# A change to a kernel

A Trainium2 kernel in raw Bass. Each change is traced through the code before it is run; then its result is given, and at the end why.

## The inputs

From the reference program:

~~~python
kernel_name = 'mk_seq_preln_d1_jaxref_r4_5ad24f'
_drawn_inputs = setup_inputs
def setup_inputs(seed: int=0):
    np.random.seed(seed)
    _w = jnp.asarray
    def _L0_attn_setup():
        import jax, jax.numpy as jnp
        import numpy as np
        EMB = 256
        HEADS = 16
        key = jax.random.key(seed)
        ks = jax.random.split(key, 6)
        s = 1.0 / np.sqrt(EMB)
        x = jax.random.normal(ks[0], (2, 512, EMB), dtype=jnp.float32)
        Wk = jax.random.normal(ks[1], (EMB, EMB), dtype=jnp.float32) * s
        Wq = jax.random.normal(ks[2], (EMB, EMB), dtype=jnp.float32) * s
        Wv = jax.random.normal(ks[3], (EMB, EMB), dtype=jnp.float32) * s
        Wo = jax.random.normal(ks[4], (EMB, EMB), dtype=jnp.float32) * s
        bo = jax.random.normal(ks[5], (EMB,), dtype=jnp.float32) * s
        return {'x': x, 'Wk': Wk, 'Wq': Wq, 'Wv': Wv, 'Wo': Wo, 'bo': bo}
    _L0_attn_in = _L0_attn_setup()
    def _L0_ffn_setup():
        import jax, jax.numpy as jnp
        import numpy as np
        B, T, D = (4, 512, 256)
        H, DH, E, SEL = (8, 64, 5, 2)
        def _topk_mask(logits, k):
            _, idx = jax.lax.top_k(logits, k)
            return jnp.sum(jax.nn.one_hot(idx, logits.shape[-1], dtype=logits.dtype), axis=-2)
        key = jax.random.key(seed)
        ks = jax.random.split(key, 7)
        s = 0.02
        x = jax.random.normal(ks[0], (B, T, D), dtype=jnp.float32)
        Wq = jax.random.normal(ks[1], (D, H * DH), dtype=jnp.float32) * s
        Wk = jax.random.normal(ks[2], (D, H * DH), dtype=jnp.float32) * s
        Ws = jax.random.normal(ks[3], (D, H * E), dtype=jnp.float32) * s
        Wd = jax.random.normal(ks[4], (D, H * E), dtype=jnp.float32) * s
        Wv = jax.random.normal(ks[5], (E, D, DH), dtype=jnp.float32) * s
        Wo = jax.random.normal(ks[6], (E, DH, D), dtype=jnp.float32) * s
        return {'x': x, 'Wq': Wq, 'Wk': Wk, 'Ws': Ws, 'Wd': Wd, 'Wv': Wv, 'Wo': Wo}
    _L0_ffn_in = _L0_ffn_setup()
    _d = {'L0_attn_x': _L0_attn_in['x'], 'L0_attn_Wk': _L0_attn_in['Wk'], 'L0_attn_Wq': _L0_attn_in['Wq'], 'L0_attn_Wv': _L0_attn_in['Wv'], 'L0_attn_Wo': _L0_attn_in['Wo'], 'L0_attn_bo': _L0_attn_in['bo'], 'L0_ffn_Wq': _L0_ffn_in['Wq'], 'L0_ffn_Wk': _L0_ffn_in['Wk'], 'L0_ffn_Ws': _L0_ffn_in['Ws'], 'L0_ffn_Wd': _L0_ffn_in['Wd'], 'L0_ffn_Wv': _L0_ffn_in['Wv'], 'L0_ffn_Wo': _L0_ffn_in['Wo']}
    _x0 = _d['L0_attn_x']
    _d['L0_attn_x'] = jax.random.normal(jax.random.fold_in(jax.random.key(seed), 1), (32, 512, 256), dtype=_x0.dtype)
    del _x0
    return _d
def setup_inputs(seed=0):
    import zlib
    import numpy as np
    out = dict(_drawn_inputs(seed))
    spreads = {}
    factors = {'L0_attn_Wk': 2.908,
     'L0_attn_Wq': 2.859,
     'L0_ffn_Wq': 8.0,
     'L0_ffn_Wk': 8.0,
     'L0_ffn_Ws': 6.204,
     'L0_ffn_Wd': 5.668,
     'L0_ffn_Wv': 2.857,
     'L0_ffn_Wo': 2.765}
    for name, (base, spread) in spreads.items():
        noise = np.random.default_rng([zlib.crc32(name.encode()), seed]).standard_normal(out[name].shape)
        drawn = base * np.exp(spread * noise) if base else spread * noise
        out[name] = jnp.asarray(drawn.astype(out[name].dtype))
    for name, factor in factors.items():
        out[name] = (out[name] * factor).astype(out[name].dtype)
    return out
~~~

## The kernel

This version passes the check below. Parts that the changes do not touch are left out, as marked.

~~~python
from contextlib import ExitStack
import numpy as np
import concourse.bass as bass
from concourse import mybir
NB, T, D = 32, 512, 256
F32, BF, F32R = mybir.dt.float32, mybir.dt.bfloat16, mybir.dt.float32r
ALU, ACT, AX = mybir.AluOpType, mybir.ActivationFunctionType, mybir.AxisListType
A_FROM, E_FROM, V_FROM = 0, 6, 7
F_FROM, X_FROM, U_FROM = 30, 35, 36
MIX, MIX_MORE = (33, 37, 40, 43), (34, 38, 42, 43)
PERIOD, FIRST, BEYOND = 16, -20, 64
SPLIT = 12
PLACE = {
    "front": [(28, 1), (29, 1), (32, 1), (33, 1), (34, 2), (37, 1), (40, 1), (40, 2)],
    "tx": [(-16, 2), (-15, 2)],
    "tn": [(26, 2), (26, 2)],
    "pj": [(-14, 1), (-13, 1), (-12, 1), (-11, 2)],
    "v": [(-12, 2), (-10, 2), (-7, 2), (-4, 2)],
    "wo": [(23, 0), (23, 1), (23, 2)],
    "gates": [(29, 2), (30, 1), (30, 2), (31, 1)],
    "fo": [(57, 1), (58, 1)],
    "tu": [(54, 1), (54, 1), (54, 2)],
    "sums": [(39, 1), (43, 1), (47, 0), (51, 0)],
    "tro": [(39 + 4 * p, 2) for p in range(4)],
    "mx": [(4 + 4 * j, 1) for j in range(4)],
    "fmx": [(34, 1), (37, 2), (41, 2), (45, 2)],
}
HOLD = {"mx": 0.5, "fmx": 0.5}
def banks():
    order = sorted((r % PERIOD, s, list(PLACE).index(name), i)
                   for name, places in PLACE.items() for i, (r, s) in enumerate(places))
    free, chosen = [0, 0], {}
    for turn in range(2):
        for r, s, kind, i in order:
            name = list(PLACE)[kind]
            now = 2 * (r + PERIOD * turn) + s
            if name == "fo":
                free = [max(free[0], free[1], now) + 1] * 2
                continue
            k = min((0, 1), key=lambda k: (max(free[k], now), free[k]))
            free[k] = max(free[k], now) + HOLD.get(name, 1)
            chosen[name, i] = k
    return chosen
BANK = banks()
CHUNKS = ((0, 1), (2,), (3,))
THREE = ((0, 0), (1, 0), (0, 1))
class Waits:
    def __init__(self, e):
        self.e, self.seen = e, {}
    def wait_ge(self, sem, value):
        if value > self.seen.get(sem, 0):
            self.e.wait_ge(sem, value)
            self.seen[sem] = value
class Count(dict):
    def __missing__(self, key):
        return 0
    def up(self, key):
        self[key] += 1
        return self[key]
def program(nc, t):
    nb = t["nb"]
    ctx = ExitStack()
    with ctx:
        def sb(name, shape, dt=F32):
            return ctx.enter_context(nc.sbuf_tensor("s_" + name, shape, dt))
        def sem(name):
            return ctx.enter_context(nc.semaphore("m_" + name))
        def dram(name, shape, dt):
            return nc.dram_tensor("w_" + name, shape, dt, kind="Internal").ap()
        ident = sb("ident", [128, 128])
        ones = sb("ones", [128, 2, 32])
        sel = sb("sel", [128, 128], F32R)
        wq = sb("wq", [128, 2, 256])
        wk = sb("wk", [128, 2, 256])
        wv = sb("wv", [128, 2, 256])
        wo = sb("wo", [128, 2, 256])
        bo = sb("bo", [128, 256])
        fq = sb("fq", [128, 2, 2, 512], F32R)
        fk = sb("fk", [128, 2, 2, 512], F32R)
        fg = sb("fg", [128, 2, 2, 400], F32R)
        fo = sb("fo", [128, 5, 256])
        nhalf = sb("nhalf", [128, 4])
        xn = sb("xn", [128, 4, 256])
        xa = sb("xa", [128, 3, 4, 256])
        xt = sb("xt", [128, 2, 512])
        st = sb("st", [128, 2, 4, 6])
        mv = sb("mv", [128, 2, 4, 2])
        ve = sb("ve", [128, 2, 4])
        rs = sb("rs", [128, 2, 4])
        nm = sb("nm", [128, 2, 4])
        pt = sb("pt", [128, 2, 512], F32R)
        qs = sb("qs", [128, 8, 512], F32R)
        ks = sb("ks", [128, 8, 512], F32R)
        v32 = sb("v32", [128, 2, 4, 16, 17])
        mxa = sb("mxa", [128, 2, 16])
        mrow = sb("mrow", [16, 128], F32R)
        pa = sb("pa", [128, 3, 1024])
        t1 = sb("t1", [128, 512])
        rca = sb("rca", [128, 16])
        comb = sb("comb", [128, 512])
        ont = sb("ont", [128, 2, 512])
        xf = sb("xf", [128, 2, 2, 512], F32R)
        xg = sb("xg", [128, 4, 400])
        base = sb("base", [128, 64, 5])
        cmp = sb("cmp", [128, 4, 64, 4], BF)
        rank = sb("rank", [128, 64, 5])
        mask = sb("mask", [128, 2, 4, 2, 8, 5], BF)
        sg = sb("sg", [128, 4, 8, 5])
        wvx = sb("wvx", [128, 4, 8, 5])
        vh = sb("vh", [128, 4, 4, 64])
        ff = sb("ff", [128, 3, 2, 512])
        fh = sb("fh", [128, 2, 2, 512], F32R)
        mxf = sb("mxf", [128, 2, 8])
        frow = sb("frow", [8, 128], F32R)
        shift = sb("shift", [128, 2, 512], F32R)
        pf = sb("pf", [128, 3, 1024])
        acc = sb("acc", [128, 2, 512])
        osb = sb("osb", [128, 512])
        ts = sb("ts", [128, 128])
        rcf = sb("rcf", [128, 4, 2])
        w2 = sb("w2", [128, 4, 2, 5])
        pu = sb("pu", [128, 640])
        uu = sb("uu", [128, 5, 4, 64])
        ut = sb("ut", [128, 10, 128])
        ots = sb("ots", [128, 4, 128])
        pmax = ctx.enter_context(nc.psum_tensor("pmax", [128, 1024], F32))
        pexp = ctx.enter_context(nc.psum_tensor("pexp", [128, 1024], F32))
        oa = ctx.enter_context(nc.psum_tensor("oa", [128, 512], F32))
        of = ctx.enter_context(nc.psum_tensor("of", [128, 512], F32))
        bank = [ctx.enter_context(nc.psum_tensor(f"bank{i}", [128, 512], F32)) for i in range(2)]
        parts = dram("parts", [2, 2, 2, 2, 128, 512], F32)
        rows_a = dram("rows_a", [2, 16, 128], F32)
        rows_f = dram("rows_f", [2, 8, 128], F32)
        m = {n: sem(n) for n in (
            "w_ident w_wq w_wk w_wv w_wo w_bo w_fq w_fk w_fg w_fo x xr0 xr1 xr2 out pw0 pw1 pi0 pi1 mw mr fw fr "
            "tpx tpn pj am mt av ae apv wo fg fj fm ft fe fpv sm tro tu fo "
            "whi xt hi ml vev exa na nf xf xg sgx fhi ff mfr exf osb ots ut "
            "wlo xfl v vea nma vef nmf lo mxa ta comb ont resa mask cmp sgr lv lu mxf w2 resf init st "
            "ginit rsa rsf xb fv sum um ua ranked wvx").split()}
        def at(q, r):
            d = q - r
            return d // PERIOD if d % PERIOD == 0 and 0 <= d < PERIOD * nb else None
        def within(q, first, n):
            for k in range(n):
                if (b := at(q, first + k)) is not None:
                    return b, k
            return None, 0
        def due(q, s, name, i):
            r, slot = PLACE[name][i]
            return at(q, r) if slot == s else None
        def spot(name, i):
            r, slot = PLACE[name][i]
            return r + slot // 2
        ours = 4 * max(nb - 2, 0) + (2 if nb > 1 else 0)
        mixed, last = {}, 0
        for pair in range(ours, 4 * nb):
            for u in range(2):
                last += 2 if pair % 4 or u else 1
                mixed[pair, u] = last
        def wait_values(w, pair):
            if pair < ours:
                w.wait_ge(m["fv"], 9 * (pair + 1))
            else:
                w.wait_ge(m["lv"], 9 * (pair - ours + 1))
        def wait_products(w, pair):
            if pair < ours:
                w.wait_ge(m["um"], 4 * (pair + 1))
            else:
                w.wait_ge(m["lu"], mixed[pair, 1] - 1)
        def two_parts(b, k4):
            return fh[:, 0, :, :] if b == 0 and k4 % 2 else pt[:, :, :]
        def rows(b):
            return xa[:, b % 3, :, :]
        triples = range(FIRST, PERIOD * (nb - 1) + BEYOND)
        late = PERIOD * (nb - 1) + V_FROM + 16
        def sync_program(e):
            w = Waits(e)
            def load(b):
                if b:
                    w.wait_ge(m["tpx"], 2 * b)
                if b >= 3:
                    w.wait_ge(m["tpn"], 2 * (b - 2))
                e.dma_start(xn[:, :, :], t["x"][b].rearrange("(c p) n -> p c n", p=128)).then_inc(m["x"], 16)
            def load_again(b):
                if b >= 3:
                    w.wait_ge(m["out"], 16 * (b - 2))
                e.dma_start(rows(b), t["x"][b].rearrange("(c p) n -> p c n", p=128)).then_inc(m[f"xr{b % 3}"], 16)
            def store(b):
                w.wait_ge(m["resf"], 4 * (b + 1))
                if b:
                    w.wait_ge(m["out"], 16 * b)
                e.dma_start(t["out"][b].rearrange("(c p) n -> p c n", p=128), rows(b)).then_inc(m["out"], 16)
            def parts_out(b, k4):
                k = 4 * b + k4
                c, z = divmod(k4, 2)
                w.wait_ge(m["lo"], k + 1)
                if k >= 2:
                    w.wait_ge(m[f"pw{z}"], 16 * (k // 2))
                if b >= 2:
                    w.wait_ge(m[f"pi{c}"], 128 * (b - 1))
                e.dma_start(parts[b % 2, c, z].rearrange("s p n -> p s n"),
                            two_parts(b, k4).bitcast(F32)).then_inc(m[f"pw{z}"], 16)
            def parts_in(b, c, z):
                w.wait_ge(m[f"pw{z}"], 16 * (2 * b + c + 1))
                w.wait_ge(m["ginit"], 3)
                if b:
                    w.wait_ge(m["ae"], 32 * (b - 1) + 16 * c + 16)
                src = parts[b % 2, c, z].rearrange("s (d i g) n -> g (s d) i n", i=4, g=2)
                dst = (qs, ks)[z]
                for g in range(2):
                    both, high = ((0, 32), (16, 0))[z]
                    e.dma_start(dst[64 * g + both:64 * g + both + 32, 4 * c:4 * c + 4, :].bitcast(F32),
                                src[g]).then_inc(m[f"pi{c}"], 16)
                    e.dma_start(dst[64 * g + high:64 * g + high + 16, 4 * c:4 * c + 4, :].bitcast(F32),
                                src[g, 0:16]).then_inc(m[f"pi{c}"], 16)
            def maxima_out(b, j):
                k = 4 * b + j
                w.wait_ge(m["ml"], k + 1)
                if k:
                    w.wait_ge(m["mw"], 16 * k)
                if k >= 2:
                    w.wait_ge(m["mr"], 32 * (k - 1))
                e.dma_start(rows_a[k % 2], mrow[:, :].bitcast(F32)).then_inc(m["mw"], 16)
            def maxima_in(b, j):
                k = 4 * b + j
                w.wait_ge(m["mw"], 16 * (k + 1))
                if k:
                    w.wait_ge(m["mr"], 32 * k)
                if b:
                    w.wait_ge(m["ae"], 32 * (b - 1) + 8 * j + 8)
                src = rows_a[k % 2].rearrange("(g i c) n -> g i (c n)", g=2, i=2)
                for g in range(2):
                    e.dma_start(qs[64 * g + 48:64 * g + 49, 2 * j:2 * j + 2, :].bitcast(F32),
                                src[g:g + 1]).then_inc(m["mr"], 16)
            def expert_maxima_out(b, p):
                pair = 4 * b + p
                w.wait_ge(m["mfr"], pair + 1)
                if pair:
                    w.wait_ge(m["fw"], 16 * pair)
                if pair >= 2:
                    w.wait_ge(m["fr"], 32 * (pair - 1))
                e.dma_start(rows_f[pair % 2], frow[:, :].bitcast(F32)).then_inc(m["fw"], 16)
            def expert_maxima_in(b, p):
                pair = 4 * b + p
                w.wait_ge(m["fw"], 16 * (pair + 1))
                w.wait_ge(m["init"], 1)
                if pair:
                    w.wait_ge(m["fr"], 32 * pair)
                if pair >= 2:
                    w.wait_ge(m["fe"], 4 * (pair - 1))
                src = rows_f[pair % 2].rearrange("(u c) n -> u (c n)", u=2)
                for u in range(2):
                    e.dma_start(shift[64 * u:64 * u + 1, pair % 2, :].bitcast(F32), src[u:u + 1]).then_inc(m["fr"], 16)
            for q in triples:
# ... lines 255 to 272 left out
                for j in range(4):
                    if (b := at(q, spot("mx", j))) is not None:
                        maxima_out(b, j)
                for p in range(4):
                    if (b := at(q, spot("fmx", p))) is not None:
                        expert_maxima_out(b, p)
                if (b := at(q, -2)) is not None and b:
# ... lines 280 to 284 left out
                for j in range(4):
                    if (b := at(q, spot("mx", j))) is not None:
                        maxima_in(b, j)
                for p in range(4):
                    if (b := at(q, spot("fmx", p))) is not None:
                        expert_maxima_in(b, p)
                for k4 in range(4):
# ... lines 292 to 318 left out
        def tensor_program(e):
            w = Waits(e)
            free = {}
            def take(place, *gone):
                for name, value in free.get(place, ()):
                    w.wait_ge(m[name], value)
                free[place] = gone
                return bank[place] if place in (0, 1) else (pmax if place == "max" else pexp)
            def transpose_x(b, f):
                w.wait_ge(m["w_ident"], 16)
                w.wait_ge(m["na"], b + 1)
                bk = take(BANK["tx", f], ("xt", 2 * b + f + 1))
                for i in range(4):
                    r = e.transpose(bk[:, 128 * i:128 * i + 128], xn[:, i, 128 * f:128 * f + 128], ident[:, :])
                r.then_inc(m["tpx"], 1)
            def project(b, k4):
                c, z = divmod(k4, 2)
                w.wait_ge(m["w_wk" if z else "w_wq"], 16)
                w.wait_ge(m["xt"], 2 * (b + 1))
                bk = take(BANK["pj", k4], ("lo", 4 * b + k4 + 1))
                for f in range(2):
                    r = e.matmul(bk[:, :], (wq, wk)[z][:, f, 128 * c:128 * c + 128], xt[:, f, :],
                                 start=(f == 0), stop=(f == 1))
                r.then_inc(m["pj"], 1)
            def scores_max(b, i, qc):
                w.wait_ge(m[f"pi{i // 4}"], 128 * (b + 1))
                ps = take("max", ("mxa", 32 * b + 4 * i + qc + 1))
                for g in range(2):
                    r = e.matmul(ps[:, 512 * g:512 * g + 512], qs[64 * g:64 * g + 48, i, 128 * qc:128 * qc + 128],
                                 ks[64 * g:64 * g + 48, i, :], start=True, stop=True)
                r.then_inc(m["am"], 1)
            def transpose_max(b, j):
                w.wait_ge(m["mxa"], 32 * b + 8 * j + 8)
                bk = take(BANK["mx", j], ("ml", 4 * b + j + 1))
                e.transpose(bk[0:16, 0:128], mxa[:, (4 * b + j) % 2, :], ident[:, :]).then_inc(m["mt"], 1)
            def values(b, kc):
                w.wait_ge(m["w_wv"], 16)
                w.wait_ge(m["xt"], 2 * (b + 1))
                bk = take(BANK["v", kc], ("vev", 4 * b + kc + 1))
                for f in range(2):
                    r = e.matmul(bk[:, 0:256], xt[:, f, 128 * kc:128 * kc + 128], wv[:, f, :],
                                 start=(f == 0), stop=(f == 1))
                r.then_inc(m["av"], 1)
            def scores_exp(b, j, kc, y):
                i = 2 * j + y
                w.wait_ge(m["ginit"], 3)
                w.wait_ge(m["mr"], 32 * (4 * b + j + 1))
                ps = take("exp", ("exa", 32 * b + 8 * j + 2 * kc + y + 1))
                for g in range(2):
                    r = e.matmul(ps[:, 512 * g:512 * g + 512], ks[64 * g:64 * g + 49, i, 128 * kc:128 * kc + 128],
                                 qs[64 * g:64 * g + 49, i, :], start=True, stop=True)
                r.then_inc(m["ae"], 1)
# ... lines 371 to 383 left out
            def out_project(b, k3):
                w.wait_ge(m["w_wo"], 16)
                w.wait_ge(m["ont"], 2 * (b + 1))
                bk = take(BANK["wo", k3], ("resa", 3 * b + k3 + 1))
                for i, tc in enumerate(CHUNKS[k3]):
                    for f in range(2):
                        r = e.matmul(bk[:, 256 * i:256 * i + 256], ont[:, f, 128 * tc:128 * tc + 128], wo[:, f, :],
                                     start=(f == 0), stop=(f == 1))
                r.then_inc(m["wo"], 1)
            def transpose_n(b, f):
                w.wait_ge(m["nf"], b + 1)
                bk = take(BANK["tn", f], ("xfl", 2 * b + f + 1))
                for i in range(4):
                    r = e.transpose(bk[:, 128 * i:128 * i + 128], xn[:, i, 128 * f:128 * f + 128], ident[:, :])
                r.then_inc(m["tpn"], 1)
            def gates(b, i):
                w.wait_ge(m["wlo"], 3)
                w.wait_ge(m["xfl"], 2 * (b + 1))
                bk = take(BANK["gates", i], ("cmp", 4 * b + i + 1))
                for n, (x, y) in enumerate(THREE):
                    for f in range(2):
                        r = e.matmul(bk[:, 0:400], xf[:, x, f, 128 * i:128 * i + 128], fg[:, y, f, :],
                                     start=(n + f == 0), stop=(n + f == 3))
                r.then_inc(m["fg"], 1)
            def front(b, k8):
                p, z = divmod(k8, 2)
                w.wait_ge(m["wlo"], 3)
                w.wait_ge(m["xfl"], 2 * (b + 1))
                bk = take(BANK["front", k8], ("ff", 8 * b + k8 + 1))
                for n, (x, y) in enumerate(THREE):
                    for f in range(2):
                        r = e.matmul(bk[:, :], (fq, fk)[z][:, y, f, 128 * p:128 * p + 128], xf[:, x, f, :],
                                     start=(n + f == 0), stop=(n + f == 3))
                r.then_inc(m["fj"], 1)
            def expert_max(b, p, qc):
                pair, B = 4 * b + p, p % 2
                w.wait_ge(m["fhi"], 2 * pair + 2)
                ps = take("max", ("mxf", 4 * pair + qc + 1))
                for u in range(2):
                    r = e.matmul(ps[:, 512 * u:512 * u + 512], fh[64 * u:64 * u + 64, B, 0, 128 * qc:128 * qc + 128],
                                 fh[64 * u:64 * u + 64, B, 1, :], start=True, stop=True)
                r.then_inc(m["fm"], 1)
            def transpose_expert_max(b, p):
                pair = 4 * b + p
                w.wait_ge(m["mxf"], 4 * pair + 4)
                bk = take(BANK["fmx", p], ("mfr", pair + 1))
                e.transpose(bk[0:8, 0:128], mxf[:, pair % 2, :], ident[:, :]).then_inc(m["ft"], 1)
            def expert_exp(b, p, kc):
# ... lines 432 to 456 left out
            def expert_sums(b, p):
# ... lines 458 to 460 left out
                w.wait_ge(m["init"], 1)
                bk = take(BANK["sums", p], ("st", pair + 1))
                for a in range(2):
                    for u in range(2):
# ... lines 465 to 470 left out
            def transpose_outputs(b, p):
                pair = 4 * b + p
                w.wait_ge(m["osb"], pair + 1)
                bk = take(BANK["tro", p], ("ots", pair + 1))
                for i in range(4):
                    r = e.transpose(bk[:, 128 * i:128 * i + 128], osb[:, 128 * i:128 * i + 128], ident[:, :])
                r.then_inc(m["tro"], 1)
            def transpose_u(b, k3):
                if 4 * b + 3 >= ours:
                    w.wait_ge(m["lu"], mixed[4 * b + 3, 1])
                else:
                    w.wait_ge(m["ua"], 14 * (b + 1))
                    w.wait_ge(m["um"], 16 * (b + 1))
                bk = take(BANK["tu", k3], ("ut", 3 * b + k3 + 1))
                for n in range(4 * k3, min(4 * k3 + 4, 10)):
                    x, c2 = divmod(n, 2)
                    r = e.transpose(bk[:, 128 * (n % 4):128 * (n % 4) + 128],
                                    uu[:, x, 2 * c2:2 * c2 + 2, :].rearrange("p i k -> p (i k)"), ident[:, :])
                r.then_inc(m["tu"], 1)
            def expert_out(b, g):
                w.wait_ge(m["w_fo"], 32)
                w.wait_ge(m["ut"], 3 * (b + 1))
                two = [take(i, ("resf", 4 * b + 2 * g + i + 1)) for i in range(2)]
                for x in range(5):
                    for i in range(2):
                        r = e.matmul(two[i][:, 0:256], ut[64 * i:64 * i + 64, 2 * x + g, :],
                                     fo[64 * i:64 * i + 64, x, :], start=(x == 0), stop=(x == 4))
                r.then_inc(m["fo"], 1)
            def keep_busy(times, n=256):
                w.wait_ge(m["w_wq"], 16)
                for _ in range(times):
                    e.matmul(of[:, 0:n], wq[:, 0, 0:128], wq[:, 1, 0:n], start=True, stop=True)
            def other(q, s):
                for j in range(4):
                    if (b := due(q, s, "mx", j)) is not None:
                        transpose_max(b, j)
                for k8 in range(8):
# ... lines 508 to 530 left out
                for k3 in range(3):
                    if (b := due(q, s, "tu", k3)) is not None:
                        transpose_u(b, k3)
                for p in range(4):
                    if (b := due(q, s, "sums", p)) is not None:
                        expert_sums(b, p)
                for p in range(4):
                    if (b := due(q, s, "tro", p)) is not None:
                        transpose_outputs(b, p)
                for p in range(4):
                    if (b := due(q, s, "fmx", p)) is not None:
                        transpose_expert_max(b, p)
            for q in triples:
# ... lines 544 to 586 left out
        def scalar_program(e):
            w = Waits(e)
            def copy_xt(b, f):
                w.wait_ge(m["tpx"], 2 * b + f + 1)
                if b:
                    w.wait_ge(m["av"], 4 * b)
                    w.wait_ge(m["pj"], 4 * b)
                e.copy(xt[:, f, :], bank[BANK["tx", f]][:, :]).then_inc(m["xt"], 1)
            def high_part(b, k4):
                k = 4 * b + k4
                w.wait_ge(m["pj"], k + 1)
                for before in (k - 2,) if b == 0 else (2, 3) if k == 4 else (k - 1,):
                    if before >= 0:
                        w.wait_ge(m[f"pw{before % 2}"], 16 * (before // 2 + 1))
                e.copy(two_parts(b, k4)[:, 0, :], bank[BANK["pj", k4]][:, :]).then_inc(m["hi"], 1)
            def copy_max(b, j):
                k = 4 * b + j
                w.wait_ge(m["mt"], k + 1)
                if k:
                    w.wait_ge(m["mw"], 16 * k)
                e.copy(mrow[:, :], bank[BANK["mx", j]][0:16, 0:128]).then_inc(m["ml"], 1)
            def copy_v(b, kc):
                w.wait_ge(m["av"], 4 * b + kc + 1)
                w.wait_ge(m["ginit"], 3)
                if b >= 2:
                    w.wait_ge(m["apv"], 16 * (b - 2) + 13 + kc)
                e.copy(v32[:, b % 2, kc, :, 0:16],
                       bank[BANK["v", kc]][:, 0:256].rearrange("p (h d) -> p h d", h=16)).then_inc(m["vev"], 1)
            def exponential(b, j, kc, y):
                step = 32 * b + 8 * j + 2 * kc + y
                w.wait_ge(m["ae"], step + 1)
                if step >= 3:
                    w.wait_ge(m["apv"], (step - 3) // 2 + 1)
                e.activation(pa[:, step % 3, :], pexp[:, :], ACT.Exp, scale=0.0625).then_inc(m["exa"], 1)
            def normal(x, out, k):
                for i in range(4):
                    r = e.activation(out[:, i, :], x[:, i, :], ACT.Identity, bias=nm[:, k, i:i + 1],
                                     scale=rs[:, k, i:i + 1])
                return r
            def copy_xf(b, f):
                w.wait_ge(m["tpn"], 2 * b + f + 1)
                if b:
                    w.wait_ge(m["fj"], 8 * b)
                    w.wait_ge(m["fg"], 4 * b)
                e.copy(xf[:, 0, f, :], bank[BANK["tn", f]][:, :]).then_inc(m["xf"], 1)
            def copy_gates(b, i):
                w.wait_ge(m["fg"], 4 * b + i + 1)
                if b:
                    wait_values(w, 4 * b - 1)
                    w.wait_ge(m["mask"], b)
                e.copy(xg[:, i, :], bank[BANK["gates", i]][:, 0:400]).then_inc(m["xg"], 1)
            def sigmoid_exp(b):
                w.wait_ge(m["xg"], 4 * b + 4)
                if b:
                    w.wait_ge(m["wvx"], b)
                e.activation(sg[:, :, :, :].rearrange("p i h e -> p i (h e)"), xg[:, :, 320:360], ACT.Exp,
                             scale=-1.0).then_inc(m["sgx"], 1)
            def expert_high(b, k8):
                p, z = divmod(k8, 2)
                pair = 4 * b + p
                w.wait_ge(m["fj"], 2 * pair + z + 1)
                if pair >= 2:
                    w.wait_ge(m["fm"], 4 * (pair - 1))
                e.copy(fh[:, p % 2, z, :], bank[BANK["front", k8]][:, :]).then_inc(m["fhi"], 1)
                if pair >= 3:
                    w.wait_ge(m["fe"], 4 * (pair - 2))
                e.copy(ff[:, pair % 3, z, :], bank[BANK["front", k8]][:, :]).then_inc(m["ff"], 1)
            def copy_expert_max(b, p):
                pair = 4 * b + p
                w.wait_ge(m["ft"], pair + 1)
                if pair:
                    w.wait_ge(m["fw"], 16 * pair)
                e.copy(frow[:, :], bank[BANK["fmx", p]][0:8, 0:128]).then_inc(m["mfr"], 1)
            def expert_exponential(b, p, kc):
                step = 4 * (4 * b + p) + kc
                w.wait_ge(m["fe"], step + 1)
                if step >= 3:
                    old = step - 3
                    w.wait_ge(m["fpv"], old + 1)
                    if old % 4 == 3:
                        w.wait_ge(m["sm"], old // 4 + 1)
                    else:
                        w.wait_ge(m["sum"], 4 * (old // 4) + (4 if old % 4 == 2 else 2))
                e.activation(pf[:, step % 3, :], pexp[:, :], ACT.Exp, scale=0.125).then_inc(m["exf"], 1)
            def copy_out(b, p):
                pair = 4 * b + p
                w.wait_ge(m["fpv"], 4 * pair + 4)
                if pair:
                    w.wait_ge(m["tro"], pair)
                e.copy(osb[:, :], of[:, :]).then_inc(m["osb"], 1)
            def copy_tokens(b, p):
                pair = 4 * b + p
                w.wait_ge(m["tro"], pair + 1)
                if pair:
                    wait_products(w, pair - 1)
                e.copy(ots[:, :, :], bank[BANK["tro", p]][:, :].rearrange("p (i d) -> p i d", d=128)
                       ).then_inc(m["ots"], 1)
            def copy_u(b, k3):
                n = slice(4 * k3, min(4 * k3 + 4, 10))
                w.wait_ge(m["tu"], 3 * b + k3 + 1)
                if b:
                    w.wait_ge(m["fo"], 2 * b)
                e.copy(ut[:, n, :].rearrange("p n t -> p (n t)"), bank[BANK["tu", k3]][:, 0:128 * (n.stop - n.start)]
                       ).then_inc(m["ut"], 1)
            def other(q, s):
                for j in range(4):
                    if (b := due(q, s, "mx", j)) is not None:
                        copy_max(b, j)
                for k8 in range(8):
# ... lines 696 to 714 left out
                for k3 in range(3):
                    if (b := due(q, s, "tu", k3)) is not None:
                        copy_u(b, k3)
                for p in range(4):
                    if (b := due(q, s, "tro", p)) is not None:
                        copy_tokens(b, p)
                for p in range(4):
                    if (b := due(q, s, "fmx", p)) is not None:
                        copy_expert_max(b, p)
            def weights():
                for i, (name, to, n) in enumerate((("w_fq", fq, 512), ("w_fk", fk, 512), ("w_fg", fg, 400))):
                    w.wait_ge(m[name], 16)
                    e.copy(to[:, 0, :, :], ff[:, i, :, 0:n]).then_inc(m["whi"], 1)
# ... lines 728 to 754 left out
        def vector_program(e):
            w, n = Waits(e), Count()
            def step(instruction):
                instruction.then_inc(m["v"], 1)
                return n.up("v")
# ... lines 760 to 772 left out
            def statistics(x, k, some):
                made = [step(e.bn_stats(st[:, k, i, :], x[:, i, :])) for i in some]
                for i, value in zip(some, made):
                    w.wait_ge(m["v"], value)
                    n["mv", k] = step(e.bn_aggr(mv[:, k, i, :], st[:, k, i, :]))
            def variance(k):
                w.wait_ge(m["v"], n["mv", k])
                return e.tensor_scalar_add(ve[:, k, :], mv[:, k, :, 1], 1e-5)
            def shift_rows(k):
                return e.scalar_tensor_tensor(nm[:, k, :], mv[:, k, :, 0], -1.0, rs[:, k, :], ALU.mult, ALU.mult)
            def low_part(b, k4):
                k = 4 * b + k4
                w.wait_ge(m["hi"], k + 1)
                pt = two_parts(b, k4)
                e.tensor_tensor(pt[:, 1, :], bank[BANK["pj", k4]][:, :], pt[:, 0, :].bitcast(F32),
                                ALU.subtract).then_inc(m["lo"], 1)
            def row_max(b, i, qc):
                k = 4 * b + i // 2
                w.wait_ge(m["am"], 32 * b + 4 * i + qc + 1)
                if k >= 2:
                    w.wait_ge(m["mt"], k - 1)
                to = mxa[:, k % 2, :].rearrange("p (g n) -> p g n", g=2)
                place = 4 * (i % 2) + qc
                e.tensor_reduce(to[:, :, place:place + 1], pmax[:, :].rearrange("p (g n) -> p g n", g=2), AX.X, ALU.max,
                                negate=True).then_inc(m["mxa"], 1)
            def gather(b, j):
                w.wait_ge(m["apv"], 16 * b + 4 * j + 4)
                if 4 * b + j:
                    w.wait_ge(m["comb"], 4 * b + j)
                e.transpose(t1[:, :], oa[:, :]).then_inc(m["ta"], 1)
            def combine(b, j):
                a = j % 2
                w.wait_ge(m["ta"], 4 * b + j + 1)
                t4 = t1[:, :].rearrange("p (k j) -> p k j", j=32)
                k = step(e.reciprocal(rca[:, :], t4[:, :, 16]))
                w.wait_ge(m["v"], k)
                if a == 0 and 4 * b + j:
                    w.wait_ge(m["ont"], 2 * b + j // 2)
                e.tensor_tensor(comb[:, :].rearrange("p (k j) -> p k j", j=32)[:, :, 16 * a:16 * a + 16], t4[:, :, 0:16],
                                rca[:, :].unsqueeze(2).to_broadcast([128, 16, 16]), ALU.mult).then_inc(m["comb"], 1)
            def turn(b, j):
                w.wait_ge(m["comb"], 4 * b + j + 1)
                if b:
                    w.wait_ge(m["wo"], 3 * b)
                e.transpose(ont[:, j // 2, :], comb[:, :]).then_inc(m["ont"], 1)
            def residual_first(b, k3):
                x = rows(b)
                first, some = CHUNKS[k3][0], len(CHUNKS[k3])
                w.wait_ge(m["wo"], 3 * b + k3 + 1)
                w.wait_ge(m["xb"], 4 * (b + 1))
                e.tensor_tensor(x[:, first:first + some, :],
                                bank[BANK["wo", k3]][:, 0:256 * some].rearrange("p (i n) -> p i n", i=some),
                                x[:, first:first + some, :], ALU.add).then_inc(m["resa"], 1)
            def compare(b, i):
                gl, to = (x.rearrange("p (g e) -> p g e", e=5)
                          for x in (bank[BANK["gates", i]][:, 320:400], xg[:, i, 320:400]))
                w.wait_ge(m["xg"], 4 * b + i + 1)
                if b:
                    w.wait_ge(m["ranked"], 9 * b)
                for d in range(1, 5):
                    r = e.tensor_tensor(cmp[:, d - 1, 16 * i:16 * i + 16, 0:5 - d], gl[:, :, d:5], to[:, :, 0:5 - d],
                                        ALU.is_gt)
                r.then_inc(m["cmp"], 1)
            def masks(b):
                w.wait_ge(m["ranked"], 9 * b + 9)
                if b >= 2:
                    w.wait_ge(m["w2"], 4 * (b - 1))
                e.tensor_scalar(mask[:, b % 2, :, :, :, :].rearrange("p i z h e -> p (i z h e)"),
                                rank[:, :, :].rearrange("p g e -> p (g e)"), 1.5, None,
                                ALU.is_lt).then_inc(m["mask"], 1)
            def sigmoid(b):
                w.wait_ge(m["sgx"], b + 1)
                k = step(e.tensor_scalar_add(sg[:, :, :, :], sg[:, :, :, :], 1.0))
                w.wait_ge(m["v"], k)
                e.reciprocal(sg[:, :, :, :], sg[:, :, :, :]).then_inc(m["sgr"], 1)
            def weights():
                for i, (to, n) in enumerate(((fq, 512), (fk, 512), (fg, 400))):
                    w.wait_ge(m["whi"], i + 1)
                    e.tensor_tensor(to[:, 1, :, :], ff[:, i, :, 0:n], to[:, 0, :, :].bitcast(F32),
                                    ALU.subtract).then_inc(m["wlo"], 1)
            def low_xf(b, f):
                w.wait_ge(m["xf"], 2 * b + f + 1)
                e.tensor_tensor(xf[:, 1, f, :], bank[BANK["tn", f]][:, :], xf[:, 0, f, :].bitcast(F32),
                                ALU.subtract).then_inc(m["xfl"], 1)
            def expert_row_max(b, p, qc):
                pair = 4 * b + p
                w.wait_ge(m["fm"], 4 * pair + qc + 1)
                if pair >= 2:
                    w.wait_ge(m["ft"], pair - 1)
                to = mxf[:, pair % 2, :].rearrange("p (u n) -> p u n", u=2)
                e.tensor_reduce(to[:, :, qc:qc + 1], pmax[:, :].rearrange("p (u n) -> p u n", u=2), AX.X, ALU.max,
                                negate=True).then_inc(m["mxf"], 1)
            def sums_in(b, p):
                pair = 4 * b + p
                w.wait_ge(m["sm"], pair + 1)
                if pair:
                    w.wait_ge(m["w2"], pair)
                e.transpose(ts[:, :], bank[BANK["sums", p]][:, 0:128]).then_inc(m["st"], 1)
                w.wait_ge(m["st"], pair + 1)
                n["rcf"] = step(e.reciprocal(rcf[:, :, :], ts[:, :].rearrange("p (i z) -> p i z", i=4)[:, :, 0:2]))
            def expert_weights(b, p):
                pair = 4 * b + p
                w.wait_ge(m["v"], n["rcf"])
                w.wait_ge(m["mask"], b + 1)
                if pair:
                    wait_products(w, pair - 1)
                e.tensor_tensor(w2[:, :, :, :], mask[:, b % 2, :, 1, 2 * p:2 * p + 2, :],
                                rcf[:, :, :].unsqueeze(3).to_broadcast([128, 4, 2, 5]), ALU.mult).then_inc(m["w2"], 1)
# ... lines 881 to 909 left out
            def mix_outputs(b, p, u):
# ... lines 911 to 914 left out
                if b and h == 0:
                    w.wait_ge(m["tu"], 3 * b)
                if pair == ours and p:
                    w.wait_ge(m["um"], 4 * pair)
# ... lines 919 to 932 left out
            def residual_second(b, g):
                x = rows(b)
                w.wait_ge(m["fo"], 2 * b + g + 1)
                for i in range(2):
                    e.tensor_tensor(x[:, 2 * g + i, :], bank[i][:, 0:256], x[:, 2 * g + i, :],
                                    ALU.add).then_inc(m["resf"], 1)
            def other(q, s):
# ... lines 940 to 945 left out
                for p in range(4):
                    if (b := due(q, s, "sums", p)) is not None:
                        sums_in(b, p)
                for i in range(4):
                    if (b := due(q, s, "gates", i)) is not None:
                        compare(b, i)
            def residuals(q, s):
                for k3 in range(3):
                    if (b := due(q, s, "wo", k3)) is not None:
                        residual_first(b, k3)
                for g in range(2):
                    if (b := due(q, s, "fo", g)) is not None:
                        residual_second(b, g)
# ... lines 959 to 1034 left out
        def gpsimd_program(e):
            w, n = Waits(e), Count()
            def add_bias(b):
                x = rows(b)
                w.wait_ge(m["w_bo"], 16)
                w.wait_ge(m[f"xr{b % 3}"], 16 * (b // 3 + 1))
                for i in range(4):
                    e.tensor_tensor(x[:, i, :], x[:, i, :], bo[:, :], ALU.add).then_inc(m["xb"], 1)
# ... lines 1043 to 1055 left out
            def weights_in(b):
                w.wait_ge(m["mask"], b + 1)
                w.wait_ge(m["sgr"], b + 1)
                if b:
                    wait_values(w, 4 * b - 1)
                e.tensor_tensor(wvx[:, :, :, :], sg[:, :, :, :], mask[:, b % 2, :, 0, :, :],
                                ALU.mult).then_inc(m["wvx"], 1)
# ... lines 1063 to 1100 left out
            def mix_outputs(b, p, u):
# ... lines 1102 to 1105 left out
                if h == 0 and b:
                    w.wait_ge(m["tu"], 3 * b)
                if n["fv"]:
                    w.wait_ge(m["fv"], n["fv"])
# ... lines 1110 to 1166 left out
def kernel(L0_attn_x, L0_attn_Wk, L0_attn_Wq, L0_attn_Wv, L0_attn_Wo, L0_attn_bo, L0_ffn_Wq, L0_ffn_Wk, L0_ffn_Ws,
# ... lines 1168 to 1170 left out
    def qk(w):
        return np.asarray(w).T.reshape(256, 2, 8, 16).transpose(0, 1, 3, 2).reshape(256, 256)
# ... lines 1173 to 1189 left out
    t = {k: nc.dram_tensor("in_" + k, v.shape, mybir.dt.from_np(v.dtype), kind="ExternalInput").ap()
         for k, v in arrays.items()}
    t["out"] = nc.dram_tensor("out_y", (nb, T, D), mybir.dt.float32, kind="ExternalOutput").ap()
# ... lines 1193 to 1197 left out
~~~

## The check

Each version is built for the chip and then run in the instruction-level simulator with its race detector on. The run must end, and the outputs must be finite and agree with the reference within bounds. A version can fail by a data race, a semaphore race, a deadlock, NaN or inf, wrong values, a read of memory that it has not written, or a refusal by the build. The simulator fills memory that was never written with NaN and refuses most reads of bytes that still belong to an earlier tile.

## Change 1, to the kernel above

~~~diff
--- before.py
+++ after.py
@@ -25,7 +25,7 @@
     "mx": [(4 + 4 * j, 1) for j in range(4)],
     "fmx": [(34, 1), (37, 2), (41, 2), (45, 2)],
 }
-HOLD = {"mx": 0.5, "fmx": 0.5}
+HOLD = {"mx": 0.5, "fmx": 0.5, "tu": 0.5, "v": 0.75, "sums": 1.25}
 def banks():
     order = sorted((r % PERIOD, s, list(PLACE).index(name), i)
                    for name, places in PLACE.items() for i, (r, s) in enumerate(places))
~~~

### Trace

1. The diff has one hunk. `HOLD` gains `"tu": 0.5, "v": 0.75, "sums": 1.25`. It is read only in `banks()`, as `free[k] = max(free[k], now) + HOLD.get(name, 1)`. It can therefore change `BANK[name, i]`, meaning which of PSUM `bank0`/`bank1` a tenant uses. Semaphores, counts, shapes and program order are unchanged.

2. New assignment by hand, second turn, times relative to 32. The first turn ends with `tro2` on 0, leaving free = (33, 32), so (1, 0).
- f2→1, mx3→0, tx0→0, f3→1, tx1→0, pj0→1, fmx0→0 (5.5), f4→0 (7), sums3→1 (7.25).
- pj1→0 (8), tro3→1 (9), pj2→0, mx0→1, v0→1 (10.75), f5→0, pj3→1, fmx1→0.
- tu0→0, tu1→1, v1→0 (14.75), tu2→1 (14.5), wo0→1 (15.5), wo1→0, sums0→1, wo2→0, tro0→1.
- f6→0, mx1→1, f7→0, fo both, v2→0, fmx2→1, fo both, tn0→0, tn1→1, sums1→0, tro1→1.
- f0→0, mx2→1, v3→1, f1→0, gates0→1, fmx3→0, gates1→0, gates2→1, sums2→0, gates3→1, tro2→0.

3. Old assignment by the same method. f2 through sums3 is the mirror image. pj1→0 follows sums3 there; tro3→1 follows f4. From pj2 to tu2 it is equal. wo0→0 follows v1, and the rest up to f7 is mirrored. fo0 to gates2 is equal, then gates3→0 follows sums2 and tro2→1 follows gates2. The new neighbours are therefore few: f4→pj1, sums3→tro3, tu2→wo0, gates2→gates3, sums2→tro2, besides v1→wo1 and mirrored seams.

4. Can some reader still use the old bank number? Printed readers index `bank[BANK[...]]` with the same key as the writer: `copy_xt`, `high_part`, `low_part`, `copy_u`, `sums_in`, `compare`, `residual_first`, `copy_tokens`. `expert_out` and `residual_second` use banks 0 and 1 literally, and `banks()` still advances both for `fo`. Names agree.

5. Can a new tenant overwrite a bank still being read, or collide on it? The Trainium skill's PSUM page says two engines on one bank and quadrant at once raise an error. `take` waits on the release recorded for that very place: `for name, value in free.get(place, ()): w.wait_ge(m[name], value)`. Each release is the last read: "lo" follows "hi", "xfl" follows "xf", "cmp" follows "xg" by `w.wait_ge(m["xg"], 4 * b + i + 1)`, and "ff" is the second of the two copies of a front bank. Protection is dynamic and holds for any mapping.

6. Could the new waits form a cycle? First, tenants of the same slot: f2/mx3 are 1/0, pj0/fmx0 1/0, pj2/mx0 0/1, pj3/fmx1 1/0, tu0/tu1 0/1, v1/tu2 0/1, wo1/sums0 0/1, wo2/tro0 0/1, f6/mx1 0/1, v2/fmx2 0/1, tn0/tn1 0/1, f0/mx2 0/1, gates0/fmx3 1/0. No pair shares a bank, so differing orders inside `other` cannot cross.

7. f4 (34,2) → pj1 at residue 3, slot 1. "ff" sits behind `w.wait_ge(m["fe"], 4 * (pair - 2))`, with pair = 4b+2, so it needs all fe of pair 4b-1. Is any of those issued after pj1? That pair's sums fall at r = 51, residue 3 slot 0, before pj1. The sums consume its last `pf`, as `if old % 4 == 3: w.wait_ge(m["sm"], ...)` indicates. So those fe come earlier on TensorE; no cycle there.

8. tu2 (6,2) → wo0 (7,0). `copy_u` waits only for `tu` and `fo` at 2b, the previous batch's. The old map had v1 (6,2) → wo0 (7,0), also a ScalarE release across the same boundary, and no later PE result is named by `copy_u`.

9. sums3→tro3 and sums2→tro2 wait for "st" from slot 0 to slot 2; `sums_in` needs `sm` of its own pair and `w2` of the pair before. The old map already needed "st" one slot later, sums2→gates3. gates2→gates3 needs "cmp", whose waits `ranked` 9b, `mask` b and values 4b-1 concern the previous batch and are already met for gates0.

10. First and last batches: absent tenants only make `free` point further back, to an older release. The driver loops and parts of `other` are left out, so the exact interleaving there cannot be read; the printed waits show no backward dependence.

11. Weighing: the change reshuffles two banks under a guard that follows the shuffle. The riskiest new access is pj1 writing bank 0 right after f4, closed by the "ff" value recorded in `take` and by sums3 preceding pj1. The forecast is a pass, with a small remainder for deadlock in unseen ordering.

Verdict before the run: it passes the check (chance of passing: 90 in 100).

### Result

The version passed the check. It also gave the right result on a Trainium2 chip.

## Why change 1 passed

A near version deadlocked:

~~~text
DeadlockException: Deadlock detected!
simulate(): machine quiescent with 15 timeline(s) still parked — deadlock:
  Core 0: PE waits for DVE, DVE waits for PE.
  Core 0: PE is stuck at I-3992 (Matmult, kernel.py:476): m_resa (Sem172) is 5 and must be >= 6. DVE I-36152 (TensorTensor, kernel.py:823) would add 1, but comes 2 instructions after I-36149, where DVE is stuck; 90 more instructions would add to it.
  Core 0: DVE is stuck at I-36149 (EventSemaphore, just before kernel.py:796): m_am (Sem126) is 80 and must be >= 81. PE I-3999 (Matmult, kernel.py:347) would add 1, but comes 6 instructions after I-3992, where PE is stuck; 943 more instructions would add to it.
[cut]
~~~

From that version to this one:

~~~diff
--- before.py
+++ after.py
@@ -26,5 +26,5 @@
     "fmx": [(34, 1), (37, 2), (41, 2), (45, 2)],
 }
-HOLD = {"mx": 0.5, "fmx": 0.5, "sums": 1.5}
+HOLD = {"mx": 0.5, "fmx": 0.5, "tu": 0.5, "v": 0.75, "sums": 1.25}
 def banks():
     order = sorted((r % PERIOD, s, list(PLACE).index(name), i)
~~~

The risk is deadlock, because `take` makes TensorE wait for the release of the bank's previous tenant. The message's `m_resa` 6 is `("resa", 3 * b + k3 + 1)` with b = 1, k3 = 2, so the tenant before is `wo` 2. Counted from the left-out marks, line 476 is the transpose in `transpose_outputs`, so that is the stuck Matmult. `wo` 2 (23, 2) and `tro` 0 (39, 2) both fall on residue 7, slot 2.

In the near run, TensorE waited there for `residual_first`. VectorE stood before that, in `row_max` (line 796), needing `m_am` 81, which `scores_max` gives 6 instructions after the stuck Matmult.

With `"sums": 1.5` and the default 1 for `tu` and `v`, `sums` 0 goes to bank 0 and holds it to 17.5. `wo` 2 takes bank 1 to 17, and `tro` 0 picks the smaller, bank 1 again.

With `HOLD = {"mx": 0.5, "fmx": 0.5, "tu": 0.5, "v": 0.75, "sums": 1.25}`, `v` 1 holds bank 0 to 14.75 and `tu` 2 bank 1 to 14.5. `wo` 0 goes to 1, `wo` 1 to 0, `sums` 0 to 1 until 16.75, `wo` 2 to 0 until 17, and `tro` 0 to 1. The two differ, as in the kernel before (`wo` 2 on 1, `tro` 0 on 0). The rule comes from the code and the message.

The trace in hindsight. Step 6 decided it: "wo2/tro0 0/1" is exactly the pair that shares a bank in the near version. Steps 2 and 3 recount correctly, including the closing state (33, 32). Step 11 ranked pj1 after f4 as the riskiest access, while the near run points to `wo` 2 and `tro` 0. Step 6 argued from orders inside `other`, but the release is given in `residual_first`, called from the separate `residuals`. Steps 7 and 10 leaned on left-out parts of `expert_sums` and of the driver loops; the result settles those doubts for this version, in the simulator and in the reported chip run.

To carry over. When a change alters which of two PSUM banks a tenant gets, recompute the map and check tenants due in the same slot: if one waits for another's release, see whether the releasing engine first needs work that TensorE issues later.
